# A change to a kernel

A Trainium2 kernel in raw Bass. Each change is traced through the code before it is run; then its result is given, and at the end why.

## The inputs

From the reference program:

~~~python
kernel_name = 'mk_gps_d1_gnn_r8_0d03de'
~~~

The reference program's inputs, by name, type and shape:

~~~text
x: float32 [6250, 256]
src: int32 [100000]
dst: int32 [100000]
L0_gnn_W1: float32 [256, 256]
L0_gnn_b1: float32 [256]
L0_gnn_W2: float32 [256, 256]
L0_gnn_b2: float32 [256]
L0_mix_kln_weight: float32 [8, 1, 32]
L0_mix_kln_bias: float32 [8, 1, 32]
L0_mix_vln_weight: float32 [8, 1, 32]
L0_mix_vln_bias: float32 [8, 1, 32]
L0_ffn_gate_w: float32 [256, 8]
L0_ffn_gate_b: float32 [8]
L0_ffn_w1: float32 [8, 256, 1024]
L0_ffn_b1: float32 [8, 1024]
L0_ffn_w2: float32 [8, 1024, 256]
L0_ffn_b2: float32 [8, 256]
~~~

## The kernel

This version passes the check below. Parts that the changes do not touch are left out, as marked.

~~~python
from contextlib import ExitStack
import concourse.bass as bass
from concourse import mybir
ALU = mybir.AluOpType
ACT = mybir.ActivationFunctionType
AX = mybir.AxisListType
F32 = mybir.dt.float32
F16 = mybir.dt.float16
BF16 = mybir.dt.bfloat16
I32 = mybir.dt.int32
U32 = mybir.dt.uint32
U16 = mybir.dt.uint16
ds = bass.ds
P = 128
N, D = 6250, 256
NB = -(-N // P)
LASTROWS = N - (NB - 1) * P
LD = 4
HD = 3
E = 100000
EP = 125
EC = E // EP
# ... lines 23 to 31 left out
GR = 16
RING = 2 * GR
GW = 544
SR, SB = 16, 8
AR = 4
KR = 8
LB = 4
CW = 2
CU = 16
AGW = D + 1
XO, RW = AGW, AGW + D + 1
NOROW = 1 << 20
LN_EPS, HEAD_EPS = 1e-5, 1e-5
def chunk_plan():
    plan, c0, t0 = [], 0, 0
    for cols in (352, 448):
        tiles = (cols * EP + NB * (P - 1)) // P
        tiles = -(-tiles // SB) * SB
        plan.append((c0, cols, t0, tiles))
        c0 += cols
        t0 += tiles
    assert c0 == EC
    return plan
CHUNKS = chunk_plan()
VSHARE = 3
TILES = sum(c[3] for c in CHUNKS)
WMAX = max(c[1] for c in CHUNKS)
TMAX = max(c[3] for c in CHUNKS)
B7 = 7
NQ = 7
assert TMAX <= 2 * WMAX and HD <= LD and NB % HD == 1 and NB % NQ == 0 and NB // NQ % 2 == 1 and CAPR >= TQ * (P + TM2) >= CAP and EP * EC == E and TMAX <= 512 and NB % B7 == 0
T0 = CHUNKS[0][3]
COLS0, COLS1 = CHUNKS[0][1], CHUNKS[1][1]
HEAD0, KV_AT = 1, 1 + NB // HD + 1
OWN0 = KV_AT
assert len(CHUNKS) == 2 and OWN0 * GR + 4 * NB < CHUNKS[1][3] and NB % LD == 1 and COLS1 % LB == 0
# ... lines 68 to 76 stand in the diff
    split = rank + NB + RB1
    sort = split + 5
    decode = sort + COLS1
    costs = [430] * NB + [8000] + [1100] * (NB + RB1) + [700] * 5 + ([1070] + [350] * (LB - 1)) * (COLS1 // LB) + [3000]
    assert len(costs) == decode + 1
    done, k, spent, total = [], 0, 0, sum(costs)
    for t in range(T0):
        while k < len(costs) and spent < total * (t + 1) // (T0 - RING):
# ... lines 85 to 87 left out
    assert done[-1] == len(costs)
    assert all(b - a < RB1 for a, b in zip(done, done[1:]) if rank <= a < split)
    return done, place, rank, sort, decode
SIDE, PLACE, RANK, SORT, DECODE = side_plan()
PLACE_AT = next(t for t in range(T0) if SIDE[t] > PLACE)
DECODE_AT = next(t for t in range(T0) if SIDE[t] > DECODE)
def side_by(t, first, n):
    return n if t >= T0 else min(max(SIDE[t] - first, 0), n) if t >= 0 else 0
def columns_by(t):
    return min(max(SIDE[t] - SORT, 0), COLS1) if t >= 0 else 0
def xcols(b):
    return ds(b * RW + XO, D)
def xblocks(XA, b, nb):
    return XA[:, ds(b * RW, nb * RW)].rearrange("p (j w) -> p j w", w=RW)[:, :, XO:XO + D]
def load_weights(eng, w1, w2, b2, f1, f2, fb2, e, s_w):
    eng.dma_start(w1[:, :].rearrange("p (k f) -> p k f", k=2),
                  f1[ds(e, 1), :, :].rearrange("a (k p) f -> p (a k) f", p=P)).then_inc(s_w, 16)
    eng.dma_start(w2[:, :].rearrange("p (f d) -> p f d", f=FT),
                  f2[ds(e, 1), :, :].rearrange("a (f p) d -> p (a f) d", p=P)).then_inc(s_w, 16)
    eng.dma_start(b2[:, :], fb2[ds(e, 1), :].partition_broadcast(P)).then_inc(s_w, 16)
class Tally:
    def __init__(self, sem):
        self.sem, self.base, self.i, self.k, self.j = sem, 0, 0, 0, 0
    def loop(self, i, k):
        self.base, self.i, self.k, self.j = self.base + self.j, i, k, 0
    def end(self, n):
        assert self.j == self.k, (self.sem, self.j, self.k)
# ... lines 115 to 118 left out
    def value(self, back=0):
# ... lines 120 to 126 left out
def build_program(nc, x, src, dst, w1t, w2t, gb1, gb2, kw, kb, vw, vb, gate_w, gate_b, f1, fb1, f2, fb2, out):
# ... lines 128 to 131 left out
    with ExitStack() as ctx:
        def sb(name, shape, dt):
            return ctx.enter_context(nc.sbuf_tensor(name, shape, dt))
        k = {
# ... lines 136 to 140 left out
            "parts": sb("parts", [P, 2], F32),
# ... lines 142 to 147 left out
            "w_0": sb("w_0", [P, GR * GW // 2], F32),
            "b2_0": sb("b2_0", [P, D], F32),
            "s_w0": ctx.enter_context(nc.semaphore("weights_0")),
            "psum": [ctx.enter_context(nc.psum_tensor(f"bank{i}", [P, 512], F32)) for i in range(8)],
            "zst": ctx.enter_context(nc.semaphore("expert_rows_zeroed")),
        }
        k["w1_0"], k["w2_0"] = k["w_0"][:, 0:2 * F], k["w_0"][:, 2 * F:2 * F + FT * D]
        with ExitStack() as c2:
            k["XA"] = c2.enter_context(nc.sbuf_tensor("XA", [P, NB * RW], F32))
# ... lines 157 to 162 left out
def edges(nc, ctx, kk, dram, x, src, dst, w1t, w2t, gb1, gb2, kw, kb, vw, vb, gate_w, gate_b):
    def sb(name, shape, dt):
        return ctx.enter_context(nc.sbuf_tensor(name, shape, dt))
    def sem(name):
        return ctx.enter_context(nc.semaphore(name))
    tab, buf = dram["tab"], dram["buf"]
    parts = kk["parts"]
    XA, ident, upper, upinc, ones, eps = (kk[n] for n in ("XA", "ident", "upper", "upinc", "ones", "eps"))
    W1, W2, brow, gw, gb = (kk[n] for n in ("W1", "W2", "brow", "gw", "gb"))
# ... lines 172 to 177 stand in the diff
    G2 = kk["w_0"][:, :].bitcast(F16)
    ones16 = sb("ones16", [P, 2], F16)
    zero16 = sb("zero16", [P, P], F16)
    zero32 = sb("zero32", [P, P], F32)
    iota_t = sb("iota_t", [P, TMAX], F16)
# ... lines 183 to 191 left out
    work = sb("work", [P, 8 * EC], BF16)
    srci = work[:, 0:2 * EC].bitcast(I32)
    dsti = work[:, 2 * EC:4 * EC].bitcast(I32)
    tmpi = work[:, 4 * EC:6 * EC].bitcast(I32)
    tmpj = work[:, 6 * EC:8 * EC].bitcast(I32)
    cen = work[:, 0:2 * LD * D].bitcast(F32)
    sqr = work[:, 2 * LD * D:4 * LD * D].bitcast(F32)
    KW = P + 1
    xs, xts = cen[:, 0:2 * D], cen[:, 2 * D:4 * D]
    kn = work[:, 4 * LD * D:4 * LD * D + 2 * LD * 2 * KW].bitcast(F32)
    blk = sb("blk", [P, EC], BF16)
    v1 = sb("v1", [P, EC], F32)
    v2 = sb("v2", [P, EC], F32)
    onesw = sb("onesw", [P, WMAX], BF16)
    cum = sb("cum", [P, 3 * WMAX], F32)
    pos = sb("pos", [P, WMAX], F32)
    tf = sb("tf", [P, WMAX], F32)
    iota_i = cum[:, 0:TMAX].bitcast(I32)
    posi = cum[:, 0:WMAX].bitcast(I32)
    tli = cum[:, WMAX:2 * WMAX].bitcast(I32)
# ... lines 212 to 214 left out
    before = sb("before", [P, P], BF16)
# ... lines 216 to 219 left out
    begin16 = cum[:, 2 * WMAX:2 * WMAX + WMAX // 2].bitcast(BF16)
    mcol = sb("mcol", [P, 4], F32)
    mcoli = sb("mcoli", [P, 4], I32)
# ... lines 223 to 229 stand in the diff
    DI = HT[:, :].bitcast(I32)
    idx = sb("idx", [P, TILES], I32)
# ... lines 232 to 239 stand in the diff
    lane16 = cum[:, 2 * WMAX:2 * WMAX + WMAX // 2].bitcast(F16)
    hs = sb("hs", [P, LD * HEADS], F32)
    hm = sb("hm", [P, LD * HEADS], F32)
# ... lines 243 to 250 left out
    s_stat, s_sd, s_xn, s_hi, s_lo = sem("ln_statistics"), sem("ln_std"), sem("xn_ready"), sem("high_part"), sem("low_part")
    s_tb = [sem("parts_stored_0"), sem("parts_stored_1")]
    s_tbc = sem("parts_read")
    s_mk, s_mu, s_bg, s_cp = sem("masks_made"), sem("masks_multiplied"), sem("begins_ready"), sem("places_copied")
# ... lines 255 to 261 stand in the diff
    s_cen, s_sq, s_ss, s_hstd, s_kn, s_kg = (sem(n) for n in (
        "heads_centred", "heads_squared", "heads_variance", "heads_std", "heads_normal", "heads_multiplied"))
    s_zero, s_agg = sem("zeros_ready"), sem("sums_zero")
# ... lines 265 to 268 left out
    s_w2s, s_w2n, s_w2m, s_w2r, s_parts = (sem(n) for n in (
        "w2_squared", "w2_norms", "w2_largest_norm", "w2_norm_root", "parts_scale"))
    s_tt, s_tc, s_tm = sem("table_x_transposed"), sem("table_x_t_copied"), sem("table_products")
    s_xr = [sem(f"x_again_{n}") for n in range(LD)]
    s_x0 = sem("x_added_again")
    s_past = sem("past_a_wait")
    block = ctx.enter_context(nc.Block())
    def masked(c, m):
        return mask[0:EP, m % B7 * WMAX:m % B7 * WMAX + CHUNKS[c][1]]
# ... lines 278 to 280 left out
    def _(sp):
# ... lines 282 to 284 left out
        sp.dma_start(XA[0:LASTROWS, xcols(NB - 1)], x[(NB - 1) * P:N, :]).then_inc(s_xl, 16)
        sp.sem_inc(s_x, 16)
        with sp.Fori(0, NB // (2 * LD)) as i:
            sp.wait_ge(s_x, i * 16 + 16)
            sp.dma_start(xblocks(XA, i * (2 * LD), 2 * LD),
                         x[ds(i * (2 * LD * P), 2 * LD * P), :].rearrange("(j p) d -> p j d", p=P)).then_inc(s_x, 16)
        sp.wait_ge(s_zero, 1)
        flat, zeros = buf.rearrange("r w -> (r w)").rearrange("(p n) -> p n", p=P), G[:, 0:GR * 2 * D].bitcast(F32)
        per, width = NX * CAPR * RW // P, GR * D
# ... lines 294 to 296 left out
        for n, row in enumerate((vw, vb)):
# ... lines 298 to 307 left out
    def _(pool):
        pool.iota(iota_i[:, :], [[1, TMAX]], base=0, channel_multiplier=0).then_inc(s_pc, 1)
# ... lines 310 to 313 left out
                           pattern=[[-1, P]], channel_multiplier=1).then_inc(s_pc, 1)
        pool.affine_select(out=upper[:, :], in_=ones[:, :], compare_op=ALU.is_gt, fill=0.0, base=0,
                           pattern=[[1, P]], channel_multiplier=-1).then_inc(s_pc, 1)
# ... lines 317 to 323 stand in the diff
            pool.dma_start(tab[rows, :].rearrange("(j p) d -> p j d", p=P),
                           TB[:, o:o + nb * 2 * D].rearrange("p (j d) -> p j d", j=nb)).then_inc(s_tb[h], 16)
        with pool.Fori(0, NB // (2 * LD)) as i:
            for h in range(2):
                store(h, LD, ds((i * 2 + h) * (LD * P), LD * P), i * 2 + (h + 1))
# ... lines 329 to 332 left out
        pool.memset(G[:, 0:GR * 2 * D].bitcast(F32), 0.0).then_inc(s_zero, 1)
        pool.memset(G2[:, 2 * D:GR * GW:GW], 1.0).then_inc(s_one, 1)
        pool.wait_ge(zst, 16 * -(-(NX * CAPR * RW // P) // (GR * D)))
        pool.memset(G[:, 2 * D:GR * GW:GW], 1.0).then_inc(s_one, 1)
        pool.wait_ge(s_one, 2)
        for t in range(TILES):
            if t in (0, T0):
# ... lines 340 to 346 left out
    def _(act):
# ... lines 348 to 350 left out
        act.dma_start(gw[:, :].rearrange("p (k o) -> p k o", k=2), gate_w.rearrange("(k p) o -> p k o", p=P)).then_inc(s_par, 16)
        act.dma_start(gb[:, :], gate_b.rearrange("(a n) -> a n", a=1).partition_broadcast(P)).then_inc(s_par, 16)
        for n, col in enumerate((kw, kb)):
# ... lines 354 to 359 stand in the diff
            act.activation(lnsd[:, h * LD:h * LD + nb], lnmv[:, 2 * h * LD + 1:2 * (h * LD + nb):2], ACT.Sqrt,
                           bias=eps[:, :]).then_inc(s_sd, 1)
        def normal(h, nb, b, k):
            act.wait_ge(s_nrm, k)
            for j in range(nb):
                q = h * LD + j
                ins = act.activation(XA[:, xcols(b + j)], XA[:, xcols(b + j)], ACT.Identity, bias=lnmr[:, q:q + 1],
                                     scale=lnrs[:, q:q + 1])
            ins.then_inc(s_xn, 1)
        def turned(g, nb):
            act.wait_ge(s_tt, g + 1)
            if g >= 2:
                act.wait_ge(s_tm, g - 1)
            act.activation(xT[g % 2][:, 0:nb * D], psV[g % 2][:, 0:nb * D], ACT.Copy).then_inc(s_tc, 1)
        def high(g, nb):
            u, d = g // 2, g % 2
            act.wait_ge(s_tm, g + 1)
            if u >= 2 and d == 0:
                act.wait_ge(s_tb[u % 2], 16 * (u // 2))
            o = (u % 2 * LD + 2 * d) * 2 * D
# ... lines 380 to 394 stand in the diff
                    act.wait_ge(s_parts, 1)
# ... lines 396 to 422 stand in the diff
            act.wait_ge(s_ss, m + 1)
            act.activation(hq[:, 0:nb * HEADS], hq[:, 0:nb * HEADS], ACT.Sqrt, scale=1.0 / (HC - 1)).then_inc(s_hstd, 1)
        with act.Fori(0, NB // HD) as m:
# ... lines 426 to 428 left out
        def own(b, h):
            act.wait_ge(s_xt, b + 1)
            act.activation(xs[:, h * D:(h + 1) * D], XA[:, xcols(b)], ACT.Copy).then_inc(s_xs, 1)
            act.wait_ge(s_xt, b + 3)
            act.wait_ge(s_xp, b + 1)
            act.activation(xts[:, h * D:(h + 1) * D], psV[h][:, 0:D], ACT.Copy).then_inc(s_xtc, 1)
# ... lines 435 to 437 left out
    def _(pe):
        pe.wait_ge(s_pc, 7)
        pe.wait_ge(s_dc, 2)
        pe.sem_inc(s_col, KR)
        pe.sem_inc(s_kg, 1)
        pe.sem_inc(s_xt, 2)
        pe.sem_inc(s_xp, 2)
        def turn(g, b, nb):
            if g % 2 == 0:
                pe.wait_ge(s_xn, g // 2 + 1)
            if g >= 2:
                pe.wait_ge(s_tc, g - 1)
            for j in range(nb):
                for k in range(2):
                    o = (b + j) * RW + XO + k * P
                    ins = pe.transpose(psV[g % 2][:, (2 * j + k) * P:(2 * j + k + 1) * P], XA[:, o:o + P], ident[:, :])
            ins.then_inc(s_tt, 1)
        def table(g, nb):
            pe.wait_ge(s_tc, g + 1)
            if g >= 4:
                pe.wait_ge(s_lo, g // 2 - 1)
            for j in range(nb):
                for k in range(2):
                    ins = pe.matmul(psM[g % 4][:, j * D:(j + 1) * D], xT[g % 2][:, (2 * j + k) * P:(2 * j + k + 1) * P],
                                    W2[:, k * D:(k + 1) * D], start=(k == 0), stop=(k == 1))
            ins.then_inc(s_tm, 1)
        def table_of(i, between):
            turn(4 * i, 8 * i, 2)
            for g in range(4 * i, 4 * i + 4):
                between(g % 4)
                if g < 4 * i + 3:
                    turn(g + 1, 2 * g + 2, 2)
                table(g, 2)
            between(4)
        def counted(c, b, pp):
            cols = CHUNKS[c][1]
# ... lines 474 to 477 left out
        def place(c, pq):
            tiles = CHUNKS[c][3]
            pe.wait_ge(s_mc, c + 1)
            pe.matmul(pq[0:SROWS, 0:1], ends[0:NB, :], mc16[0:NB, 0:1], start=True, stop=True).then_inc(s_ec, 1)
            pe.wait_ge(s_ge, c + 1)
            pe.matmul(pq[0:1, 0:tiles], ones16[0:NB, 0:1], ge[0:NB, 0:tiles], start=True, stop=True).then_inc(s_bk, 1)
        def ranked(c, b, ring):
            cols = CHUNKS[c][1]
# ... lines 486 to 490 left out
            if b >= len(ring):
                pe.wait_ge(s_cp, c * NB + b - len(ring) + 1)
            out = ring[b % len(ring)][0:EP, 0:cols]
            pe.matmul(out, before[0:EP, 0:EP], masked(c, m), start=True, stop=False)
            pe.matmul(out, of_row[0:SROWS, b:b + 1].to_broadcast([SROWS, EP]), begin16[0:SROWS, 0:cols],
# ... lines 496 to 503 stand in the diff
                                HT[0:EP, q * TMAX:q * TMAX + tiles], start=False, stop=False, skip_group_check=True)
# ... lines 505 to 511 stand in the diff
            if t == 0:
                pe.wait_ge(s_one, 2)
# ... lines 514 to 520 left out
            pe.matmul(psA[t % AR][:, 0:AGW], lhs, g[:, o + D:o + 2 * D + 1], start=True, stop=True)
            pe.matmul(psA[t % AR][:, 0:D], lhs, g[:, o:o + D], start=False, stop=True, skip_group_check=True).then_inc(s_tile, 1)
        pe.wait_ge(s_par, 16 * 9)
        pe.wait_ge(s_w2s, 1)
        for k in range(2):
# ... lines 526 to 555 stand in the diff
            if t == 0:
                pe.wait_ge(s_dec, 1)
            if t <= PLACE_AT:
                for k in range(side_by(t - 2, 0, NB), side_by(t - 1 if t < PLACE_AT else T0, 0, NB)):
                    counted(1, k, psV[0])
            if t == PLACE_AT:
                place(1, psV[1])
            for k in range(side_by(t - 2, RANK, NB), side_by(t - 1, RANK, NB)):
                ranked(1, k, (psV[0], psV[1], psG[0], psG[1]))
            if columns_by(t - 2) == 0 < columns_by(t - 1):
                pe.wait_ge(s_cp, 2 * NB)
                clear(1)
# ... lines 568 to 574 stand in the diff
        def products(m, pieces, last):
            for piece in pieces:
                j, h = piece // 2, piece % 2
                o = (j * 2 + h) * KW
                ins = pe.matmul(psG[h][:, 0:KW], kn[:, o:o + P], kn[:, o:o + KW], start=False, stop=False,
                                skip_group_check=True)
                if piece == last:
                    ins.then_inc(s_kg, 1)
        def own(b, part):
            h = b % 2
            if part == 0:
                pe.wait_ge(s_xs, b + 1)
                pe.wait_ge(s_xtc, b + 1)
                for n in range(2):
                    ins = pe.transpose(psV[h][:, n * P:(n + 1) * P], xs[:, h * D + n * P:h * D + (n + 1) * P], ident[:, :])
# ... lines 590 to 597 left out
        for h in range(2):
            pe.matmul(psG[h][:, 0:KW], zero32[:, :], W1[:, 0:KW], start=True, stop=False, skip_group_check=True)
        for t in range(T0, TILES):
            g, s = (t - T0) // GR, (t - T0) % GR
            if g == KV_AT and s == 0:
                for h in range(2):
                    ins = pe.matmul(psG[h][:, 0:KW], zero32[:, :], W1[:, 0:KW], start=False, stop=True,
                                    skip_group_check=True)
                ins.then_inc(s_kg, 1)
                for h in range(2):
                    pe.wait_ge(s_dg, h + 1)
                    pe.matmul(psV[0][:, h * P:(h + 1) * P], ones[:, :], kvw[:, (4 + h) * P:(5 + h) * P], start=True,
# ... lines 610 to 620 left out
    def _(v):
        step_count = Tally(s_v)
        step = step_count.add
        def wait(back=0):
            v.wait_ge(s_v, step_count.value(back))
# ... lines 626 to 632 stand in the diff
        v.wait_ge(s_pc, 7)
        v.tensor_copy(iota_t[:, :], iota_i[:, :])
        v.tensor_scalar(iota_1[:, :], iota_i[:, 0:P], 1.0, None, ALU.add)
# ... lines 636 to 642 left out
        wait()
        v.memset(to_row[:, NB - 1:NB], 1.0)
        v.memset(to_row[:, 64 + NB - 1:64 + NB], 1.0)
# ... lines 646 to 652 stand in the diff
        wait()
        v.tensor_copy(blk[0:EP, :], tmpi[0:EP, :])
        step(v.tensor_copy(v1[0:EP, :], tmpj[0:EP, :]))
# ... lines 656 to 659 left out
        step(v.tensor_scalar(v2[0:EP, :], tmpj[0:EP, :], 256.0, 1.0, ALU.mult, ALU.add))
        wait()
        step(v.tensor_tensor(v2[0:EP, :], v2[0:EP, :], tmpi[0:EP, :], ALU.add))
        wait()
        def stats(h, nb, at):
            for j in range(nb):
                q = h * LD + j
                step(v.bn_stats(lnst[:, 6 * q:6 * q + 6], XA[:, at(j)]))
            wait()
            v.sem_inc(s_past, 1)
# ... lines 670 to 673 left out
        def scale(h, nb, k):
# ... lines 675 to 677 left out
            v.scalar_tensor_tensor(out=lnmr[:, h * LD:h * LD + nb], in0=lnmv[:, 2 * h * LD:2 * (h * LD + nb):2],
                                   scalar=-1.0, in1=lnrs[:, h * LD:h * LD + nb], op0=ALU.mult, op1=ALU.mult).then_inc(s_nrm, 1)
        def low(h, nb, k):
            o = h * LD * 2 * D
            tb = TB[:, o:o + nb * 2 * D].rearrange("p (j d) -> p j d", j=nb)
            for d in range(-(-nb // 2)):
                w = min(2, nb - 2 * d)
                v.wait_ge(s_hi, k + d)
                ins = v.scalar_tensor_tensor(out=tb[:, 2 * d:2 * d + w, 0:D],
                                             in0=psM[2 * h + d][:, 0:w * D].rearrange("p (j d) -> p j d", j=w),
                                             scalar=parts[:, 0:1], in1=tb[:, 2 * d:2 * d + w, D:2 * D],
# ... lines 689 to 713 stand in the diff
        step(v.tensor_scalar(parts[:, 1:2], parts[:, 1:2], TINY, 1.0 / PARTS, ALU.max, ALU.mult))
        wait()
        v.reciprocal(parts[:, 0:1], parts[:, 1:2]).then_inc(s_parts, 1)
        def source_onehots(t):
            v.tensor_tensor(S[:, t % SR * P:(t % SR + SB) * P].rearrange("p (j n) -> p j n", n=P),
                            iota_1[:, :].unsqueeze(1).to_broadcast([P, SB, P]),
                            srcl[:, t:t + SB].unsqueeze(2).to_broadcast([P, SB, P]), ALU.is_equal).then_inc(s_S, 1)
        offsets = []
        def tile(t):
            if (t if t < T0 else t - T0) % GR == 0:
                many = min(GR, (T0 if t < T0 else TILES) - t)
                offsets[:] = nc.values_load_multi_w_load_instructions(
                    buck[0:1, t:t + many], engines=[mybir.EngineType.DVE], min_val=0, max_val=(NB - 1) * RW,
                    skip_runtime_bounds_check_because="the place step clamps the tiles' blocks to NB - 1")[1]
            if t in (0, T0):
                source_onehots(t)
            if t % SB == SB // 2 and t + SB // 2 not in (T0, TILES):
# ... lines 731 to 734 left out
            o = offsets[(t if t < T0 else t - T0) % GR]
            v.tensor_tensor(XA[:, ds(o, AGW)], XA[:, ds(o, AGW)], psA[t % AR][:, 0:AGW], ALU.add).then_inc(s_ev, 1)
        v.sem_inc(s_xtc, 2)
        v.sem_inc(s_xa, 2)
        v.memset(kn[:, P:LD * 2 * KW:KW], 1.0)
        def mask_of(c, m, b):
            c0, cols = CHUNKS[c][0:2]
            if m >= B7:
                v.wait_ge(s_mu, m - B7 + 1)
            v.tensor_scalar(masked(c, m), blk[0:EP, c0:c0 + cols], iota_b[0:EP, b:b + 1], None,
                            ALU.is_equal).then_inc(s_mk, 1)
        def place(c, pp, pq):
            _, cols, ch0, tiles = CHUNKS[c]
            R = SROWS
            v.wait_ge(s_mu, (2 * c + 1) * NB)
            step(v.tensor_tensor_scan(summed[0:R, 0:cols], onesw[0:R, 0:cols], pp[0:R, 0:cols], 0.0, ALU.mult, ALU.add))
            wait()
            step(v.tensor_scalar(mcoli[0:R, 0:1], summed[0:R, cols - 1:cols], float(P - 1), None, ALU.add))
            wait()
            step(v.tensor_scalar(mcoli[0:R, 1:2], mcoli[0:R, 0:1], 7, None, ALU.logical_shift_right))
            wait()
            v.tensor_copy(mc16[0:NB, 0:1], mcoli[0:NB, 1:2]).then_inc(s_mc, 1)
            step(v.tensor_copy(mcol[0:R, 0:1], mcoli[0:R, 1:2]))
            wait()
            v.wait_ge(s_ec, c + 1)
            step(v.tensor_scalar(mcol[0:R, 1:2], pq[0:R, 0:1], mcol[0:R, 0:1], float(P), ALU.subtract, ALU.mult))
            step(v.tensor_copy(mcol[0:NB, 2:3], pq[0:NB, 0:1]))
            wait()
            step(v.scalar_tensor_tensor(out=begins[0:R, 0:cols], in0=summed[0:R, 0:cols], scalar=mcol[0:R, 1:2],
                                        in1=pp[0:R, 0:cols], op0=ALU.add, op1=ALU.subtract))
            v.tensor_scalar(ge[0:NB, 0:tiles], iota_t[0:NB, 0:tiles], mcol[0:NB, 2:3], None, ALU.is_ge).then_inc(s_ge, 1)
            wait()
            step(v.tensor_copy(begin16[0:R, 0:cols], begins[0:R, 0:cols]))
            wait()
            v.tensor_tensor(begin16[64:R, 0:cols], begins[64:R, 0:cols], begin16[64:R, 0:cols],
                            ALU.subtract).then_inc(s_bg, 1)
            v.wait_ge(s_bk, c + 1)
            step(v.tensor_scalar(buck[0:1, ch0:ch0 + tiles], pq[0:1, 0:tiles], float(NB - 1), float(RW),
                                 ALU.min, ALU.mult))
            wait()
            v.sem_inc(s_pl, 1)
        def rank(c, r, ring):
            cols, n = CHUNKS[c][1], len(ring)
            m = (2 * c + 1) * NB + r
            if r < NB:
                if r >= B7:
                    v.wait_ge(s_cp, c * NB + r - B7 + 1)
                mask_of(c, m, r)
            if r >= n:
                b = r - n
                v.wait_ge(s_mu, m - n + 1)
                if b:
                    v.wait_ge(s_cp, c * NB + b)
                v.copy_predicated(pos[0:EP, 0:cols], masked(c, m - n).bitcast(U16),
                                  ring[b % n][0:EP, 0:cols]).then_inc(s_cp, 1)
        def split(cols, lane):
            wait()
            step(v.tensor_copy(posi[0:EP, 0:cols], pos[0:EP, 0:cols]))
            yield
            wait()
            step(v.tensor_scalar(tli[0:EP, 0:cols], posi[0:EP, 0:cols], 7, None, ALU.logical_shift_right))
            yield
            wait()
            step(v.tensor_copy(tf[0:EP, 0:cols], tli[0:EP, 0:cols]))
            yield
            wait()
            step(v.tensor_scalar(tli[0:EP, 0:cols], posi[0:EP, 0:cols], P - 1, None, ALU.bitwise_and))
            yield
            wait()
            step(v.tensor_copy(lane[0:EP, 0:cols], tli[0:EP, 0:cols]))
            wait()
            yield
        def decode(c):
# ... lines 808 to 815 stand in the diff
            wait()
            step(v.tensor_tensor(idx[:, ch0:ch0 + tiles], d, e, ALU.bitwise_or))
            step(v.tensor_scalar(a, b, 255, None, ALU.bitwise_and))
# ... lines 819 to 869 stand in the diff
            for b in range(NB):
                mask_of(1, 2 * NB + b, b)
                yield
            place(1, psV[0], psV[1])
            yield
            for r in range(NB + RB1):
                rank(1, r, (psV[0], psV[1], psG[0], psG[1]))
                yield
            v.wait_ge(s_cp, 2 * NB)
            yield from split(cols, lane16)
            for k in range(0, cols, LB):
                col = COLS0 + k
                q = col % KR
                v.wait_ge(s_col, col + LB)
                v.tensor_tensor(LH[0:EP, q * P:(q + LB) * P].rearrange("p (j n) -> p j n", n=P),
                                iota_t[0:EP, 0:P].unsqueeze(1).to_broadcast([EP, LB, P]),
                                lane16[0:EP, k:k + LB].unsqueeze(2).to_broadcast([EP, LB, P]),
                                ALU.is_equal).then_inc(s_lh, LB)
                for j in range(LB):
                    v.tensor_scalar(HT[0:EP, (q + j) * TMAX:(q + j) * TMAX + tiles], iota_t[0:EP, 0:tiles],
                                    tf[0:EP, k + j:k + j + 1], None, ALU.is_equal).then_inc(s_ht, 1)
# ... lines 891 to 894 left out
        v.wait_ge(s_agg, 1)
        for t in range(T0):
# ... lines 897 to 900 left out
        def heads(m, s, nb):
# ... lines 902 to 927 left out
            elif s == 8:
                wait()
                v.wait_ge(s_kg, m + 1)
                v.tensor_tensor(kn[:, 0:nb * 2 * KW].rearrange("p (k w) -> p k w", w=KW)[:, :, 0:P].rearrange(
                    "p k (g d) -> p k g d", d=HC), cen[:, w].rearrange("p (k g d) -> p k g d", d=HC, k=nb * 2),
                    hr[:, 0:nh].rearrange("p (k g) -> p k g", k=nb * 2).unsqueeze(3).to_broadcast(
                        [P, nb * 2, P // HC, HC]), ALU.mult).then_inc(s_kn, 1)
        def key_values():
# ... lines 936 to 939 left out
            for h in range(2):
                v.tensor_scalar(kvw[:, (4 + h) * P:(5 + h) * P], ident[:, :], psG[h][:, P:P + 1], None, ALU.mult).then_inc(s_dg, 1)
# ... lines 942 to 964 left out
        def own(b):
            v.wait_ge(s_xp, b + 3)
            v.tensor_tensor(XA[:, xcols(b)], XA[:, xcols(b)], psG[b % 2][:, 0:D], ALU.add).then_inc(s_xa, 1)
            v.wait_ge(s_xr[b % LD], 16 * (b // LD + 1))
            v.wait_ge(s_xa, b + 3)
            v.tensor_tensor(XA[:, xcols(b)], XA[:, xcols(b)], xr[b % LD], ALU.add).then_inc(s_x0, 1)
# ... lines 971 to 980 left out
def nodes(nc, ctx, kk, dram, f1, f2, fb2, out):
    def sb(name, shape, dt):
        return ctx.enter_context(nc.sbuf_tensor(name, shape, dt))
    def sem(name):
        return ctx.enter_context(nc.semaphore(name))
    XA, ident, ones, eps, gw, gb = (kk[n] for n in ("XA", "ident", "ones", "eps", "gw", "gb"))
# ... lines 987 to 1019 left out
    def _(sp):
        def store(t, nb):
            sp.dma_start(out[t * NQ * P:(t * NQ + nb) * P, :].rearrange("(j p) d -> p j d", p=P),
                         xblocks(XA, t * NQ, nb)).then_inc(s_xo, 16)
# ... lines 1024 to 1029 left out
        sp.dma_start(out[(NB - 1) * P:N, :], XA[0:LASTROWS, xcols(NB - 1)]).then_inc(s_xo, 16)
        sp.wait_ge(s_xo, 16 * (NT + 1))
    @block.scalar
    def _(act):
        for n in range(STEPS):
            t = batch(n, NORM)
            if t is not None:
                act.wait_ge(s_nv, t + 1)
                act.activation(nsd[:, :], nmv[:, 1:2 * NQ:2], ACT.Sqrt, bias=eps[:, :]).then_inc(s_ns, 1)
            m = blk(n, GATE)
            if m is not None:
# ... lines 1041 to 1044 left out
                act.activation(ut[:, g * D:(g + 1) * D], psU[g][:, 0:D], ACT.Copy).then_inc(s_ut, 1)
            m = blk(n, NORM)
            if m is not None:
                if m % NQ == 0:
                    act.wait_ge(s_nr, m // NQ + 1)
                act.activation(XA[:, m * RW:m * RW + D], XA[:, xcols(m)], ACT.Identity, bias=nmr[:, m % NQ:m % NQ + 1],
                               scale=nrs[:, m % NQ:m % NQ + 1]).then_inc(s_x2, 1)
# ... lines 1052 to 1084 left out
    def _(v):
        count = Tally(s_v)
        step = count.add
        def wait():
            v.wait_ge(s_v, count.value())
# ... lines 1090 to 1092 left out
        step(v.tensor_scalar(rcn[:, :], XA[:, D:NB * RW:RW], 1.0, kk["parts"][:, 0:1], ALU.max, ALU.mult))
# ... lines 1094 to 1100 left out
        def route(t, s):
            mine = slice(t * NQ, (t + 1) * NQ)
# ... lines 1103 to 1117 left out
            elif s == 6:
                v.tensor_tensor(g3(r1[:, :]), io8, wide(q[1][:, :]), ALU.is_equal).then_inc(s_oh, 1)
# ... lines 1120 to 1149 left out
            elif s == 19:
                v.tensor_scalar(sidx[:, mine], q[0][:, :], float(NX * CAPR), None, ALU.add).then_inc(s_sl, 1)
        for n in range(STEPS):
            t = batch(n, NORM)
            if t is not None:
# ... lines 1155 to 1157 left out
                v.scalar_tensor_tensor(out=nmr[:, :], in0=nmv[:, 0:2 * NQ:2], scalar=-1.0, in1=nrs[:, :],
                                       op0=ALU.mult, op1=ALU.mult).then_inc(s_nr, 1)
            m = blk(n, 0)
            if m is not None:
                v.scalar_tensor_tensor(out=XA[:, xcols(m)], in0=XA[:, m * RW:m * RW + D], scalar=rcn[:, m:m + 1],
                                       in1=XA[:, xcols(m)], op0=ALU.mult, op1=ALU.add).then_inc(s_x1, 1)
# ... lines 1164 to 1189 left out
def experts(nc, ctx, kk, dram, f1, fb1, f2, fb2, out):
    def sb(name, shape, dt):
        return ctx.enter_context(nc.sbuf_tensor(name, shape, dt))
    def sem(name):
        return ctx.enter_context(nc.semaphore(name))
# ... lines 1195 to 1282 left out
    def _(act):
        act.wait_ge(s_bt, 1)
        act.activation(b1c[:, :], bank[6][:, 0:NX * FT], ACT.Copy).then_inc(s_bc, 1)
# ... lines 1286 to 1304 left out
    def _(v):
        count = Tally(s_v)
        def step(ins):
            count.add(ins)
            v.wait_ge(s_v, count.value())
        step(v.memset(zr[:, :], 0.0))
        for n in range(HALVES):
# ... lines 1312 to 1337 left out
            v.sem_inc(s_fin, 1)
# ... lines 1339 to 1373 left out
~~~

## The check

Each version is built for the chip and then run in the instruction-level simulator with its race detector on. The run must end, and the outputs must be finite and agree with the reference within bounds. A version can fail by a data race, a semaphore race, a deadlock, NaN or inf, wrong values, a read of memory that it has not written, or a refusal by the build. The simulator fills memory that was never written with NaN and refuses most reads of bytes that still belong to an earlier tile.

## Change 1, to the kernel above

~~~diff
--- before.py
+++ after.py
@@ -68,9 +68,13 @@
 RB0, RB1 = 2, 4
 SROWS = 64 + NB
 PAIRS = NB // (2 * LD)
-COUNTS = (25, 24)
-RANKS = (12, 12, 12, 13)
-assert sum(COUNTS) == NB and sum(RANKS) == NB and len(COUNTS + RANKS) == PAIRS
+RANKS = (16, 17, 16)
+EARLY = len(RANKS) + 1
+GROUPS = 4 * PAIRS + 1
+assert sum(RANKS) == NB and EARLY < PAIRS and COLS0 % LB == 0
+def late_at(g):
+    return 3 + 5 * (g - 4 * EARLY)
+assert late_at(GROUPS - 1) + 5 < COLS0 // LB
 def side_plan():
     place = NB
     rank = place + 1
@@ -172,6 +176,7 @@
     bank = kk["psum"]
     psV, psP, psG, psQ = bank[2:4], bank[4], bank[5:7], bank[7]
     psA = [bank[0], bank[1], psP, psQ]
+    psS = [(psP, psQ), tuple(psV)]
     psM = [bank[0], bank[1], psG[0], psG[1]]
     zst = kk["zst"]
     G = sb("G", [P, GR * GW], F16)
@@ -223,7 +228,7 @@
     LH = sb("LH", [P, KR * P], F16)
     LV = sb("LV", [P, KR * 2 * P], F16)
     HT = sb("HT", [P, KR * TMAX], F16)
-    xT = [LV[:, n * 4 * D:(n + 1) * 4 * D].bitcast(F32) for n in range(2)]
+    xT = [work[:, n * 4 * D:(n + 1) * 4 * D].bitcast(F32) for n in range(2)]
     w2s = HT[:, 0:4 * D].bitcast(F32)
     xr = [sqr[:, n * D:(n + 1) * D] for n in range(LD)]
     ge = HT[:, 0:TMAX]
@@ -232,8 +237,6 @@
     srcl = sb("srcl", [P, TILES], F16)
     buck = sb("buck", [1, TILES], I32)
     S = sb("S", [P, SR * P], F16)
-    here = sb("here", [P, 3 * GR], F32)
-    posh, tfh, v1h = (here[:, n * GR:(n + 1) * GR] for n in range(3))
     hv = sb("hv", [P, 2 * 2], F32)
     hrow = cum[:, 0:2 * D]
     b2r = cum[:, 2 * D:3 * D]
@@ -255,7 +258,7 @@
     s_mc, s_ec, s_ge, s_bk = (sem(n) for n in ("tile_counts", "tile_ends", "tiles_past_ends", "tile_buckets"))
     s_lh, s_lv, s_ht, s_col, s_sx, s_dec = (sem(n) for n in (
         "lane_onehot", "lane_values", "tile_onehot", "columns_sorted", "sort_closed", "sort_read"))
-    s_posh = sem("places_at_hand")
+    s_z32 = sem("zero_column")
     s_g = [sem(f"gathered_{i}") for i in range(RING)]
     s_one, s_pl, s_late = sem("ring_ones"), sem("place_read"), sem("rows_loaded_late")
     s_S, s_tile, s_ev = sem("source_onehot"), sem("tile_summed"), sem("tile_added")
@@ -317,7 +320,6 @@
         pool.affine_select(out=upinc[:, :], in_=ones[:, :], compare_op=ALU.is_ge, fill=0.0, base=0,
                            pattern=[[1, P]], channel_multiplier=-1).then_inc(s_pc, 1)
         pool.iota(mi[:, 0:NB], [[P, NB]], base=1, channel_multiplier=1).then_inc(s_pc, 1)
-        pool.memset(XA[:, :].rearrange("p (b w) -> p b w", w=RW)[:, :, 0:AGW], 0.0).then_inc(s_agg, 1)
         def store(h, nb, rows, low):
             pool.wait_ge(s_lo, low)
             o = h * LD * 2 * D
@@ -354,6 +356,9 @@
             flat = col.rearrange("h a c -> (h a c)").rearrange("(k p a) -> k p a", k=2, a=1)
             for h in range(2):
                 act.dma_start(hv[:, 2 * h + n:2 * h + n + 1], flat[h]).then_inc(s_par, 16)
+        act.wait_ge(s_z32, 1)
+        act.activation(XA[:, :].rearrange("p (b w) -> p b w", w=RW)[:, :, 0:AGW],
+                       zero32[:, 0:1].unsqueeze(2).to_broadcast([P, NB, AGW]), ACT.Copy).then_inc(s_agg, 1)
         act.wait_ge(s_dc, 1)
         def std(h, nb, k):
             act.wait_ge(s_stat, k)
@@ -380,15 +385,12 @@
             act.activation(TB[:, o:o + nb * 2 * D].rearrange("p (j d) -> p j d", j=nb)[:, :, D:2 * D],
                            psM[g % 4][:, 0:nb * D].rearrange("p (j d) -> p j d", j=nb), ACT.Copy,
                            scale=parts[:, 0:1]).then_inc(s_hi, 1)
-        n = NB // (2 * LD)
-        for i in range(n):
+        def normals(i):
             for h in range(2):
                 std(h, LD, i * 2 + (h + 1))
             for h in range(2):
                 normal(h, LD, (i * 2 + h) * LD, i * 2 + (h + 1))
-            if i == 0:
-                act.wait_ge(s_w2m, 1)
-                act.activation(parts[:, 1:2], parts[:, 1:2], ACT.Sqrt).then_inc(s_w2r, 1)
+        def table_of(i):
             for g in range(4 * i, 4 * i + 4):
                 turned(g, 2)
                 if g == 0:
@@ -396,27 +398,42 @@
                 if g > 4 * i:
                     high(g - 1, 2)
             high(4 * i + 3, 2)
-        std(0, 1, 2 * n + 1)
-        normal(0, 1, NB - 1, 2 * n + 1)
-        turned(4 * n, 1)
-        high(4 * n, 1)
+        normals(0)
+        act.wait_ge(s_w2m, 1)
+        act.activation(parts[:, 1:2], parts[:, 1:2], ACT.Sqrt).then_inc(s_w2r, 1)
+        for i in range(1, EARLY):
+            normals(i)
+            table_of(i - 1)
+        for i in range(EARLY, PAIRS):
+            normals(i)
+        std(0, 1, 2 * PAIRS + 1)
+        normal(0, 1, NB - 1, 2 * PAIRS + 1)
+        table_of(EARLY - 1)
         act.wait_ge(s_pc, 7)
-        def values(i, k0, mine):
+        for col in range(COLS0):
+            for g in range(4 * EARLY, GROUPS):
+                if col == LB * (late_at(g) + 1):
+                    turned(g, 1 if g == GROUPS - 1 else 2)
+                if col == LB * (late_at(g) + 3):
+                    high(g, 1 if g == GROUPS - 1 else 2)
+            if col % LB == 0:
+                act.wait_ge(s_lh, col + LB)
+            q = col % KR
+            for n, v in enumerate((v1, v2)):
+                if n or col % VSHARE != VSHARE - 1:
+                    ins = act.activation(LV[0:EP, (2 * q + n) * P:(2 * q + n + 1) * P], LH[0:EP, q * P:(q + 1) * P],
+                                         ACT.Copy, scale=v[0:EP, col:col + 1])
+            ins.then_inc(s_lv, 1)
+        with act.Fori(0, COLS1 // CU) as i:
             for j in range(CU):
                 q = j % KR
-                col = i * CU + (k0 + j)
+                col = i * CU + (COLS0 + j)
                 if j % CW == 0:
                     act.wait_ge(s_lh, col + CW)
                 for n, v in enumerate((v1, v2)):
-                    if n == 0 and not mine(j):
-                        continue
                     ins = act.activation(LV[0:EP, (2 * q + n) * P:(2 * q + n + 1) * P], LH[0:EP, q * P:(q + 1) * P],
                                          ACT.Copy, scale=v[0:EP, ds(col, 1)])
                 ins.then_inc(s_lv, 1)
-        with act.Fori(0, COLS0 // CU) as i:
-            values(i, 0, lambda j: j % VSHARE != VSHARE - 1)
-        with act.Fori(0, COLS1 // CU) as i:
-            values(i, COLS0, lambda j: True)
         def heads(m, nb):
             act.wait_ge(s_cen, m + 1)
             act.activation(sqr[:, 0:nb * D], cen[:, 0:nb * D], ACT.Square).then_inc(s_sq, 1)
@@ -496,8 +513,14 @@
                       start=False, stop=True).then_inc(s_mu, 1)
         def clear(c):
             for n in range(2):
-                pe.matmul(psV[n][:, 0:CHUNKS[c][3]], zero16[0:EP, :], iota_t[0:EP, 0:CHUNKS[c][3]], start=True, stop=False,
+                pe.matmul(psS[c][n][:, 0:CHUNKS[c][3]], zero16[0:EP, :], iota_t[0:EP, 0:CHUNKS[c][3]], start=True, stop=False,
                           skip_group_check=True)
+        def column0(k):
+            q, tiles = k % KR, CHUNKS[0][3]
+            for n in range(2):
+                ins = pe.matmul(psS[0][n][:, 0:tiles], LV[0:EP, (2 * q + n) * P:(2 * q + n + 1) * P],
+                                HT[0:EP, q * TMAX:q * TMAX + tiles], start=False, stop=False, skip_group_check=True)
+            ins.then_inc(s_col, 1)
         def column(col, q, tiles):
             for n in range(2):
                 ins = pe.matmul(psV[n][:, 0:tiles], LV[0:EP, (2 * q + n) * P:(2 * q + n + 1) * P],
@@ -505,7 +528,7 @@
             ins.then_inc(s_col, 1)
         def close(c):
             for n in range(2):
-                ins = pe.matmul(psV[n][:, 0:CHUNKS[c][3]], zero16[0:EP, :], iota_t[0:EP, 0:CHUNKS[c][3]],
+                ins = pe.matmul(psS[c][n][:, 0:CHUNKS[c][3]], zero16[0:EP, :], iota_t[0:EP, 0:CHUNKS[c][3]],
                                 start=False, stop=True, skip_group_check=True)
             ins.then_inc(s_sx, 1)
         def sum_tile(t):
@@ -526,30 +549,30 @@
             ins = pe.matmul(psP[:, 0:D], ones[:, :], w2s[:, k * D:(k + 1) * D], start=(k == 0), stop=(k == 1))
         ins.then_inc(s_w2n, 1)
         def first_chunk(i, part):
-            if i < len(COUNTS):
-                b0, n = sum(COUNTS[:i]), COUNTS[i]
-                for b in range(b0 + n * part // 4, b0 + n * min(part + 1, 4) // 4):
+            if i == 0:
+                for b in range(NB * part // 5, NB * (part + 1) // 5):
                     counted(0, b, psP)
-                if i == len(COUNTS) - 1 and part == 4:
+                if part == 4:
                     place(0, psQ)
             else:
-                b0, n = sum(RANKS[:i - len(COUNTS)]), RANKS[i - len(COUNTS)]
+                b0, n = sum(RANKS[:i - 1]), RANKS[i - 1]
                 for b in range(b0 + n * part // 5, b0 + n * (part + 1) // 5):
                     ranked(0, b, (psP, psQ))
-        n = PAIRS
-        for i in range(n):
+        for i in range(EARLY):
             table_of(i, lambda part: first_chunk(i, part))
-        turn(4 * n, NB - 1, 1)
-        table(4 * n, 1)
-        pe.wait_ge(s_tc, 4 * n + 1)
+        pe.wait_ge(s_cp, NB)
         clear(0)
-        with pe.Fori(0, COLS0 // CU) as i:
-            for j in range(CU):
-                col = i * CU + j
-                if j % CW == 0:
-                    pe.wait_ge(s_lv, col + CW)
-                    pe.wait_ge(s_ht, col + (CW + GR))
-                column(col, j % KR, CHUNKS[0][3])
+        for col in range(COLS0):
+            for g in range(4 * EARLY, GROUPS):
+                nb = 1 if g == GROUPS - 1 else 2
+                if col == LB * late_at(g):
+                    turn(g, 2 * g, nb)
+                if col == LB * (late_at(g) + 2):
+                    table(g, nb)
+            if col % CW == 0:
+                pe.wait_ge(s_lv, col + CW)
+                pe.wait_ge(s_ht, col + CW)
+            column0(col)
         close(0)
         for t in range(T0):
             sum_tile(t)
@@ -568,7 +591,7 @@
             for k in range(columns_by(t - 2), columns_by(t - 1) if t < T0 - 1 else COLS1):
                 col = COLS0 + k
                 pe.wait_ge(s_lv, col + 1)
-                pe.wait_ge(s_ht, col + 1 + GR)
+                pe.wait_ge(s_ht, col + 1)
                 column(col, col % KR, CHUNKS[1][3])
                 if k == COLS1 - 1:
                     close(1)
@@ -626,7 +649,7 @@
         v.memset(eps[:, :], LN_EPS).then_inc(s_dc, 1)
         v.memset(XA[:, xcols(NB - 1)], 0.0).then_inc(s_pad, 1)
         v.memset(zero16[:, :], 0.0)
-        v.memset(zero32[:, :], 0.0)
+        v.memset(zero32[:, :], 0.0).then_inc(s_z32, 1)
         v.memset(ones16[:, :], 1.0)
         v.memset(onesw[:, :], 1.0)
         v.memset(pos[:, :], 0.0)
@@ -646,7 +669,6 @@
         v.tensor_copy(XA[:, RW - 1:NB * RW:RW], mi[:, 0:NB])
         v.tensor_scalar(kk["iota8"][:, :], iota_i[:, 0:NX], -1.0, float(NX), ALU.mult, ALU.add)
         v.memset(LH[:, :], 0.0).then_inc(s_dc, 1)
-        v.sem_inc(s_ht, GR)
         v.wait_ge(s_edge, 32)
         step(v.tensor_scalar(tmpi[0:EP, :], srci[0:EP, :], 7, None, ALU.logical_shift_right))
         step(v.tensor_scalar(tmpj[0:EP, :], dsti[0:EP, :], 3, None, ALU.logical_shift_right))
@@ -689,25 +711,27 @@
                                              op0=ALU.mult, op1=ALU.subtract)
             ins.then_inc(s_lo, 1)
         n = NB // (2 * LD)
-        def pair(i, back):
+        def lows(i):
+            for h in range(2):
+                low(h, LD, i * 4 + 2 * h + 1)
+        def pair(i, back=None):
             v.wait_ge(s_x, i * 16 + 32)
             for h in range(2):
                 stats(h, LD, lambda j: xcols(i * (2 * LD) + (h * LD + j)))
-            if back:
-                for h in range(2):
-                    low(h, LD, i * 4 + (2 * h - 3))
+            if back is not None:
+                lows(back)
+            if i:
+                v.wait_ge(s_xn, 2 * i)
             for h in range(2):
                 scale(h, LD, i * 2 + (h + 1))
         def last():
             v.wait_ge(s_xl, 16)
             stats(0, 1, lambda j: xcols(NB - 1))
+            v.wait_ge(s_xn, 2 * n)
             scale(0, 1, 2 * n + 1)
-            for h in range(2):
-                low(h, LD, 4 * (n - 1) + 2 * h + 1)
-            low(0, 1, 4 * n + 1)
         v.wait_ge(s_par, 16 * 9)
         v.tensor_tensor(w2s, W2[:, :], W2[:, :], ALU.mult).then_inc(s_w2s, 1)
-        pair(0, False)
+        pair(0)
         v.wait_ge(s_w2n, 1)
         v.tensor_reduce(parts[:, 1:2], psP[:, 0:D], AX.X, ALU.max).then_inc(s_w2m, 1)
         v.wait_ge(s_w2r, 1)
@@ -808,8 +832,8 @@
             _, cols, ch0, tiles = CHUNKS[c]
             v.wait_ge(s_sx, c + 1)
             a, b, d, e = (DI[:, n * TMAX:n * TMAX + tiles] for n in range(4))
-            v.tensor_copy(a, psV[0][:, 0:tiles])
-            step(v.tensor_copy(b, psV[1][:, 0:tiles]))
+            v.tensor_copy(a, psS[c][0][:, 0:tiles])
+            step(v.tensor_copy(b, psS[c][1][:, 0:tiles]))
             wait()
             v.tensor_scalar(d, a, 3, None, ALU.logical_shift_left)
             step(v.tensor_scalar(e, b, 8, None, ALU.logical_shift_right))
@@ -819,51 +843,44 @@
             wait()
             v.tensor_copy(srcl[:, ch0:ch0 + tiles], a).then_inc(s_dec, 1)
             v.wait_ge(s_dec, c + 1)
-        for i in range(PAIRS):
-            if i:
-                pair(i, True)
-            if i < len(COUNTS):
-                for b in range(sum(COUNTS[:i]), sum(COUNTS[:i + 1])):
-                    mask_of(0, b, b)
-                if i == 0:
-                    v.wait_ge(s_parts, 1)
-                if i == len(COUNTS) - 1:
-                    step(v.memset(mcoli[:, :], 0))
-                    place(0, psP, psQ)
-            else:
-                j = i - len(COUNTS)
-                for r in range(sum(RANKS[:j]), sum(RANKS[:j + 1])):
-                    rank(0, r, (psP, psQ))
+        for b in range(NB):
+            mask_of(0, b, b)
+        pair(1)
+        v.wait_ge(s_parts, 1)
+        step(v.memset(mcoli[:, :], 0))
+        place(0, psP, psQ)
+        for j, many in enumerate(RANKS):
+            pair(j + 2, j)
+            if j + 1 == len(RANKS):
+                for i in range(EARLY + 1, PAIRS):
+                    pair(i)
+                last()
+            for r in range(sum(RANKS[:j]), sum(RANKS[:j + 1])):
+                rank(0, r, (psP, psQ))
         for r in range(NB, NB + RB0):
             rank(0, r, (psP, psQ))
-        last()
         v.wait_ge(s_cp, NB)
         for _ in split(COLS0, pos):
             pass
-        def sort(i, tiles=T0, share=VSHARE):
-            v.wait_ge(s_ht, i * CU + GR)
-            v.tensor_copy(posh[0:EP, :], pos[0:EP, ds(i * CU, CU)])
-            v.tensor_copy(v1h[0:EP, :], v1[0:EP, ds(i * CU, CU)])
-            v.tensor_copy(tfh[0:EP, :], tf[0:EP, ds(i * CU, CU)]).then_inc(s_posh, 1)
-            v.wait_ge(s_posh, i + 1)
-            for j in range(0, CU, CW):
-                v.wait_ge(s_col, i * CU + (j + CW))
-                for n in range(j, j + CW):
-                    q = n % KR
-                    v.tensor_scalar(LH[0:EP, q * P:(q + 1) * P], iota_t[0:EP, 0:P],
-                                    posh[0:EP, n:n + 1], None, ALU.is_equal).then_inc(s_lh, 1)
-                for n in range(j, j + CW):
-                    if n % share != share - 1:
-                        continue
-                    q = n % KR
-                    v.tensor_scalar(LV[0:EP, 2 * q * P:(2 * q + 1) * P], iota_t[0:EP, 0:P],
-                                    posh[0:EP, n:n + 1], v1h[0:EP, n:n + 1], ALU.is_equal, ALU.mult)
-                for n in range(j, j + CW):
-                    q = n % KR
-                    v.tensor_scalar(HT[0:EP, q * TMAX:q * TMAX + tiles], iota_t[0:EP, 0:tiles],
-                                    tfh[0:EP, n:n + 1], None, ALU.is_equal).then_inc(s_ht, 1)
-        with v.Fori(0, COLS0 // CU) as i:
-            sort(i)
+        v.tensor_copy(lane16[0:EP, 0:COLS0], tli[0:EP, 0:COLS0]).then_inc(s_past, 1)
+        lows(EARLY - 1)
+        for k in range(0, COLS0, LB):
+            q, tiles = k % KR, CHUNKS[0][3]
+            for u in range(2 * EARLY, 2 * PAIRS + 1):
+                if k == LB * (late_at(min(2 * u + 1, GROUPS - 1)) + 5):
+                    low(u % 2, 1 if u == 2 * PAIRS else LD, 2 * u + 1)
+            v.wait_ge(s_col, k + LB)
+            v.tensor_tensor(LH[0:EP, q * P:(q + LB) * P].rearrange("p (j n) -> p j n", n=P),
+                            iota_t[0:EP, 0:P].unsqueeze(1).to_broadcast([EP, LB, P]),
+                            lane16[0:EP, k:k + LB].unsqueeze(2).to_broadcast([EP, LB, P]),
+                            ALU.is_equal).then_inc(s_lh, LB)
+            for j in range(LB):
+                c = k + j
+                if c % VSHARE == VSHARE - 1:
+                    v.tensor_scalar(LV[0:EP, 2 * (q + j) * P:(2 * (q + j) + 1) * P], iota_t[0:EP, 0:P],
+                                    pos[0:EP, c:c + 1], v1[0:EP, c:c + 1], ALU.is_equal, ALU.mult)
+                v.tensor_scalar(HT[0:EP, (q + j) * TMAX:(q + j) * TMAX + tiles], iota_t[0:EP, 0:tiles],
+                                tf[0:EP, c:c + 1], None, ALU.is_equal).then_inc(s_ht, 1)
         decode(0)
         def second_chunk():
             cols, tiles = COLS1, CHUNKS[1][3]
~~~

### Trace

1. Hunks in order.
 - Constants: RANKS = (16,17,16), EARLY = 4, GROUPS = 25, `late_at`.
 - `psS`: chunk 0 sorts in banks 4 and 7, chunk 1 in `psV`.
 - `xT` moves from `LV` to `work[0:2048]`.
 - `here`/`posh` buffers and `s_posh` go; `s_z32` arrives.
 - The zeroing of `XA` columns 0:257 of each block moves from Pool to ACT, read from `zero32`, still raising `s_agg`.
 - ACT: `normals`/`table_of` are split and skewed by one pair; late `turned`/`high` go inside an unrolled 352-column loop.
 - PE: `clear`, `close` and `column0` use `psS`; all 49 counts go in table 0 and ranks in tables 1 to 3; late `turn`/`table` go among the columns.
 - The `s_ht` offset GR is dropped on both sides.
 - DVE: `pair` takes `back` as an index and waits on `s_xn`; all 49 masks come before `pair(1)`; the calls of `place` and the ranks are regrouped among the pairs, and the sort loop is rewritten around `lane16`; `decode` reads `psS`.

2. Constants. NB = 49, PAIRS = 49//8 = 6, GROUPS = 25 and sum(RANKS) = 49. `late_at(24)` = 3 + 5*8 = 43, and 43 + 5 = 48 < 352/4 = 88. EARLY = 4 < 6. The printed assertions hold.

3. Does the ACT zeroing read something unwritten or illegal? `v.memset(zero32[:, :], 0.0).then_inc(s_z32, 1)` is met by `act.wait_ge(s_z32, 1)`. Input and output are both [128, 49, 257], in SBUF, F32. That is 12593 elements per partition, under the 64K SBUF maximum free dimension the Trainium skill gives for ScalarE. XO = 257, so columns 0:257 touch neither `xcols` nor column RW-1 = 513. `v.wait_ge(s_agg, 1)` still stands before the tile loop. Closed.

4. Banks for the chunk-0 sort. `ranked(0, ...)` also uses `(psP, psQ)`. Can `clear(0)` clear a bank that DVE has not read out? `pe.wait_ge(s_cp, NB)` stands before it. `rank` with n = 2 copies b = r - 2 for r = 2..50, so 49 increments meet the wait. After the sort, `sum_tile(2)` writes `psA[2]` = `psP`, behind `pe.wait_ge(s_dec, 1)` at t = 0, which `decode(0)` raises after reading both banks. Closed.

5. Table 0, run on three engines, starting with DVE. `pair(0)` issues two `scale` calls, each ending `.then_inc(s_nrm, 1)`, so `s_nrm` reaches 2. DVE then waits for `s_w2n`. PE computes that before `table_of`, from `w2s`. The reduce raises `s_w2m`. ACT runs `normals(0)`, whose waits are `s_stat` 1, 2 and `s_nrm` 1, 2, then waits `s_w2m` and raises `s_w2r`. DVE takes `s_w2r` and raises `s_parts`. Up to here all engines move.

6. ACT next. The new text is `for i in range(1, EARLY): normals(i)` followed by `table_of(i - 1)`. With i = 1, `normals(1)` comes first: `std(0, LD, 3)` waits `s_stat` 3, and `normal(0, LD, 4, 3)` executes `act.wait_ge(s_nrm, 3)`. The third `s_nrm` increment comes only from the first `scale` of `pair(1)`. Only then does ACT reach `turned(0, 2)`, the first instruction that raises `s_tc`.

7. DVE next. It runs `for b in range(NB): mask_of(0, b, b)` and only after the loop `pair(1)`. `mask_of` has `if m >= B7: v.wait_ge(s_mu, m - B7 + 1)` with B7 = 7. Masks 0 to 6 need nothing, mask 7 needs `s_mu` 1, mask 15 needs 9, mask 16 needs 10 and mask 48 needs 42. So `pair(1)` needs 42 counts from PE.

8. PE next. `table_of(0, between)` does `turn(0, 0, 2)`, which waits `s_xn` 1, given by `normals(0)`. At g = 0, `between(0)` runs `first_chunk(0, 0)`: b from 49*0//5 = 0 to 49*1//5 = 9, so counts 0 to 8. Then `turn(1, 2, 2)`: g = 1 is odd and below 2, so it has no wait. Then `table(0, 2)` opens with `pe.wait_ge(s_tc, 1)`. Counts 9 onward come in `between(1)`, after this wait.

9. Does the loop close? PE needs `s_tc` 1, which ACT gives after `normals(1)`. ACT needs `s_nrm` 3, which DVE gives after mask 48. DVE is stopped at mask 16, needing `s_mu` 10, while PE has issued nine counts. The body of `counted` is left out, but `place(0)` waits `s_mu` for `(2 * c + 1) * NB` = 49 over 49 counts, so it raises one per block. None of the three waits can be met.

10. Could another increment break the cycle? `s_tc` is raised in the printed code only by `turned`. PE's preliminary increments are `s_col`, `s_kg`, `s_xt` and `s_xp`; DVE's are `s_xtc` and `s_xa`. `s_nrm` is raised only in `scale`. The version before had ACT call `turned(0)` right after `normals(0)` and the square root, before `normals(1)`, so PE got `s_tc` without any second pair. The skew removes that independence, while the DVE order requires a PE that is not held. The mask ring of 7 cannot cover the gap, since 9 + 7 = 16 masks against 49.

11. Remaining places. `xT` in `work` overlaps `srci` and `dsti`, whose DVE readers stand before `pair(0)`, and `turned(0)` needs `s_tt`, which follows `s_xn` from `pair(0)`. The overlap is ordered. `lane16` overlaps `begin16`, but it is written after `v.wait_ge(s_cp, NB)`.

12. A second suspicion is the `lane16` copy: it raises `s_past`, two `low` calls follow, then the one-hot reads `lane16`. No wait between names that copy's completion; `low` waits on `s_hi`, and the `s_col` waits start from a preset KR. The Trainium skill warns that a same-engine read after a write on VectorE needs a semaphore, though it measured one intervening DVE op as removing the staleness. This may be a reportable race. It lies after chunk 0's ranking, which the stop in step 9 keeps from being reached.

13. Weighing. The cycle of steps 6 to 9 depends on no timing: PE at `table(0)`, ACT at `normals(1)`, DVE at mask 16. It comes before every doubtful access found later, and nothing earlier showed a build fault. The forecast is that the run stops with these engines waiting on each other.

Verdict before the run: it deadlocks (chance of passing: 3 in 100).

### Result

The version deadlocked.

~~~text
DeadlockException: Deadlock detected!
simulate(): machine quiescent with 63 timeline(s) still parked — deadlock:
  core 0 I-12707: parked on SemWait { wait: SyncWait { sync_type: semaphore, id: 120, ant_name: Some("masks_multiplied"), wait_mode: sem_ge_imm, wait_value: Some(10), wait_reg: None }, receive_overhead_ns: 7 }
  core 0 I-28112: parked on SemWait { wait: SyncWait { sync_type: semaphore, id: 115, ant_name: Some("low_part"), wait_mode: sem_ge_reg, wait_value: None, wait_reg: Some("Pool_tmp_213") }, receive_overhead_ns: 8 }
  core 0 I-3341: parked on SemWait { wait: SyncWait { sync_type: semaphore, id: 111, ant_name: Some("ln_statistics"), wait_mode: sem_ge_imm, wait_value: Some(3), wait_reg: None }, receive_overhead_ns: 8 }
[cut]
~~~

## Trying a fix

Step 9 found it: "masks_multiplied" 10 is DVE at mask 16; "ln_statistics" 3 is ACT in normals(1); "low_part" is Pool, downstream. The message is cut. Moving pair(1) ahead of the masks breaks the loop; step 12's unguarded lane16 read gets its wait too.

~~~diff
--- before.py
+++ after.py
@@ -844,7 +844,7 @@
             v.tensor_copy(srcl[:, ch0:ch0 + tiles], a).then_inc(s_dec, 1)
             v.wait_ge(s_dec, c + 1)
+        pair(1)
         for b in range(NB):
             mask_of(0, b, b)
-        pair(1)
         v.wait_ge(s_parts, 1)
         step(v.memset(mcoli[:, :], 0))
@@ -863,5 +863,6 @@
         for _ in split(COLS0, pos):
             pass
-        v.tensor_copy(lane16[0:EP, 0:COLS0], tli[0:EP, 0:COLS0]).then_inc(s_past, 1)
+        step(v.tensor_copy(lane16[0:EP, 0:COLS0], tli[0:EP, 0:COLS0]))
+        wait()
         lows(EARLY - 1)
         for k in range(0, COLS0, LB):
~~~

pair(1) needs only loaded rows, s_xn 2 from normals(0) and ACT's std, so ACT reaches turned(0), PE passes table(0), and all 49 counts can follow. Later pairs find their s_xn, s_hi and s_lo counts. The lane16 copy now completes before its reader. Remaining risk: the late tables among the columns, never yet run, and left-out lines touching banks or work. Chance of passing: 80 in 100.

The patched version passed the check.

The run confirms the order of waits: with `pair(1)` ahead of the masks the kernel ends and agrees with the reference (the patched version was not run on a chip). The first edit cures the deadlock. It gives up masking before pair 1's rows and scaling are ready. By the printed waits, calling `table_of(0)` before `normals(1)` on ACT would break the ring too, giving up the skew there; no run tried it. No run tested either edit alone, but the `lane16` lines come after the masks and cannot have opened the ring.

## Why change 1 failed

The rule comes from the code: an engine stops at a `wait_ge` until the count arrives, so a ring of such waits never ends. Before the change, ACT called `turned` for pair 0 straight after `normals(0)` and the square root, so masks 0 to 24, which stood before the second pair on DVE, could be drained without it.

A chip would hang too: the Trainium skill's page on debugging hangs lists unsatisfiable semaphore waits as a cause.

The trace in hindsight. The forecast was right. Steps 6 to 9 decided it, and their semaphore counts hold. Step 6 gives one argument wrongly: the third argument of that `normal` call is `(i * 2 + h) * LD` = 8, not 4, which leaves its wait on `s_nrm` 3 unchanged.

The message shows ACT parked at `act.wait_ge(s_stat, k)` with k = 3, the first wait of `normals(1)` that step 6 lists; the waits for `s_stat` 4 and `s_nrm` 3 come after it. The third `s_nrm` comes from `scale` in `pair(1)`. The line that raises `s_stat` is left out; if it stands in `stats`, as the parked value suggests, the third `s_stat` comes from `pair(1)` too and the ring is the same.

Step 9's one `s_mu` per block rested on the left-out body of `counted`; the parked value 10 agrees with it.

Step 12's unwaited `lane16` copy is a separate doubt that the failing run never reached. The patched version counts the copy with `step` and adds `wait()` right after it, so whether the check would have reported the copy stays open.

To carry over. When a change moves one engine's stage ahead of a stage that another engine waits for, trace whether the moved stage's inputs can still be made while that other engine is held. Here they could not: `pair(1)` stood behind 49 masks, and the ring of 7 with the nine counts that PE had issued let only 16 through.
